# A change to a kernel

A Trainium2 kernel in raw Bass. Each change is traced through the code before it is run; then its result is given, and at the end why.

## The inputs

From the reference program:

~~~python
kernel_name = 'mk_seq_postln_d1_jaxref_r8_f0b7d1'
~~~

The reference program's inputs, by name, type and shape:

~~~text
L0_attn_w: float32 [16, 256, 128]
L0_attn_Wq: float32 [128, 128]
L0_attn_Wk: float32 [128, 128]
L0_attn_Wv: float32 [128, 128]
L0_attn_Wr: float32 [128, 128]
L0_attn_u_bias: float32 [16, 8]
L0_attn_v_bias: float32 [16, 8]
L0_ffn_Wg: float32 [128, 8]
L0_ffn_bg: float32 [8]
L0_ffn_W1: float32 [8, 128, 512]
L0_ffn_b1: float32 [8, 512]
L0_ffn_W2: float32 [8, 512, 128]
L0_ffn_b2: float32 [8, 128]
~~~

## The kernel

This version passes the check below. Parts that the changes do not touch are left out, as marked.

~~~python
from contextlib import ExitStack
import numpy as np
import concourse.bass as bass
from concourse import mybir
F32 = mybir.dt.float32
F32R = mybir.dt.float32r
ALU = mybir.AluOpType
ACT = mybir.ActivationFunctionType
AX = mybir.AxisListType
P = 128
B, L, D = 16, 256, 128
H = 16
DH = D // H
E, F = 8, 512
FC = F // P
TOK = B * L
SCALE = 1.0 / float(np.sqrt(np.float32(DH)))
EPS = 1e-5
NHI = 8
HALF = 2
LO = 16
SHIFT = HALF * LO
NREL = L + SHIFT
REL_PAD = 2 * L
GB = 2
NG = B // GB
STEP_TILES = 4
UNIT_STEPS = LO // STEP_TILES
PAIR = 2
PAIRS = H // PAIR
PAIR_UNITS = PAIR * HALF
PAIR_STEPS = PAIR_UNITS * UNIT_STEPS
# ... lines 33 to 38 stand in the diff
TAIL = PV_LAG + 1
TILES = TOK // P
CHUNK = 512
CHUNKS = TOK // CHUNK
CT = CHUNK // P
HN = E * FC
def attention_moe_kernel(nc, w_tok, wT, WqT, WkT, WvT, WrT, u_bias, v_bias, sin_low, sin_up, ident_in, earlier_in,
                         sel_in, Wg, bg, W1, b1T, W2, b2, out):
    with ExitStack() as whole:
        def sem(name):
            return whole.enter_context(nc.semaphore(name))
        def alloc(stack, name, shape, dt=F32):
            return stack.enter_context(nc.sbuf_tensor(name, shape, dt))
        def psum(stack, name, shape):
            return stack.enter_context(nc.psum_tensor(name, shape, F32))
# ... lines 54 to 64 stand in the diff
        q_key = alloc(att, "q_key", [P, HALF, 2, NHI, B, LO], F32R)
        keys = alloc(att, "keys", [P, PAIR, 2, L], F32R)
        rel = alloc(att, "rel", [P, PAIR, 2, NREL], F32R)
# ... lines 68 to 82 left out
        rel_stored = sem("rel_stored")
        C_LOADS = 9
        STORES = 6
        with ExitStack() as st:
            wT_sb = attn[:].rearrange("p t d -> p (t d)")
            wq_sb = alloc(st, "wq_sb", [P, D])
            wk_sb = alloc(st, "wk_sb", [P, D])
# ... lines 90 to 92 left out
            bias = alloc(st, "bias", [P, 4])
            rel_stage = alloc(st, "rel_stage", [P, 2, 2, REL_PAD], F32R)
# ... lines 95 to 97 left out
            stage_rel = alloc(st, "stage_rel", [P, 2, 2, 2, HALF, NHI, GB, LO], F32R)
            stage_q = alloc(st, "stage_q", [P, 2, HALF, GB, 2, P], F32R)
            stage_k = alloc(st, "stage_k", [P, 2, GB, 2, L], F32R)
            rel_ps = psum(st, "rel_ps", [P, 2, REL_PAD])
            q_ps = psum(st, "q_ps", [P, 2, CHUNK])
            k_ps = psum(st, "k_ps", [P, 2, CHUNK])
            v_ps = psum(st, "v_ps", [P, 2, CT, D])
            block = st.enter_context(nc.Block())
            def rel_view(slot, up, half):
                start = half * LO + up
                return full_v[:, slot, :, start:start + L].rearrange("p b (h x) -> p h b x", x=SHIFT)[:, :, :, 0:LO]
            def key_view(slot, half):
                return full_u[:, slot].rearrange("p b (h a l) -> p b h a l", h=NHI, a=HALF)[:, :, :, half, :]
            @block.sync
            def _(sp):
                sp.dma_start(wq_sb[:], WqT).then_inc(c_loaded, 16)
                sp.dma_start(bias[:, 0:1], u_bias).then_inc(c_loaded, 16)
                sp.dma_start(bias[:, 1:2], v_bias).then_inc(c_loaded, 16)
# ... lines 116 to 119 left out
                sp.dma_start(sins[:, 1, :], sin_up).then_inc(c_loaded, 16)
                sp.dma_start(ident[:], ident_in).then_inc(c_loaded, 16)
                for c in range(4):
# ... lines 123 to 130 stand in the diff
                    sp.wait_ge(low_done, c + 1)
                    for up in range(2):
                        for part in range(2):
                            sp.dma_start(
                                q_rel_dram[:, :, :, up, part, c * GB * LO:(c + 1) * GB * LO].rearrange(
                                    "p a b x -> p (a b) x"),
                                stage_rel[:, slot, up, part].bitcast(F32).rearrange(
# ... lines 138 to 140 left out
                        stage_q[:, slot].bitcast(F32).rearrange("p a b l x -> p a (b l x)")).then_inc(stored[slot], 16)
                    sp.dma_start(
                        key_dram[:, c * GB:(c + 1) * GB, :].rearrange("p b x -> p (b x)"),
# ... lines 144 to 150 stand in the diff
                for c in range(NG):
                    slot = c % 2
                    if c % 2 == 0:
                        pe.wait_ge(wt_loaded[c // 2], 16)
                    cols = wT_sb[:, c * CHUNK:(c + 1) * CHUNK]
# ... lines 156 to 163 left out
                    for t in range(CT):
                        last = nc.tensor.matmul(v_ps[:, slot, t, :], cols[:, t * P:(t + 1) * P], wv_sb[:],
                                                start=True, stop=True)
                    last.then_inc(v_done, 1)
                    if c == 0:
                        for up in range(2):
                            last = nc.tensor.matmul(rel_ps[:, up, :], wr_sb[:], sins[:, up, :], start=True, stop=True)
                        last.then_inc(rel_done, 1)
            @block.scalar
            def _(act):
                act.wait_ge(biases_scaled, 1)
                for c in range(NG):
# ... lines 176 to 182 left out
                    nc.scalar.activation(full_v[:, slot, :, 0:L], src, ACT.Identity,
                                         bias=bias[:, 3:4], scale=SCALE).then_inc(q_full, 1)
                    act.wait_ge(k_done, c + 1)
                    nc.scalar.copy(full_k[:, slot], k_ps[:, slot, :].rearrange("p (b i) -> p b i", b=GB)).then_inc(
# ... lines 187 to 195 left out
                    nc.scalar.copy(stage_k[:, slot, :, 0, :], full_k[:, slot]).then_inc(high_done, 1)
                    if c == 0:
                        act.wait_ge(rel_done, 1)
                        nc.scalar.copy(rel_stage[:, :, 0, :], rel_ps[:]).then_inc(rel_high, 1)
            @block.vector
            def _(dve):
# ... lines 202 to 204 left out
                nc.vector.tensor_scalar(bias[:, 2:4], bias[:, 0:2], SCALE, None, ALU.mult).then_inc(biases_scaled, 1)
                for c in range(NG):
# ... lines 207 to 211 left out
                    for up in range(2):
                        for half in range(HALF):
                            nc.vector.tensor_tensor(stage_rel[:, slot, up, 1, half], rel_view(slot, up, half),
                                                    stage_rel[:, slot, up, 0, half].bitcast(F32), ALU.subtract)
                    for half in range(HALF):
                        low = stage_q[:, slot, half, :, 1, :].rearrange("p b (h l) -> p b h l", h=NHI)
                        high = stage_q[:, slot, half, :, 0, :].bitcast(F32).rearrange("p b (h l) -> p b h l", h=NHI)
                        nc.vector.tensor_tensor(low, key_view(slot, half), high, ALU.subtract)
                    nc.vector.tensor_tensor(stage_k[:, slot, :, 1, :], full_k[:, slot],
                                            stage_k[:, slot, :, 0, :].bitcast(F32),
                                            ALU.subtract).then_inc(low_done, 1)
                    if c == 0:
                        dve.wait_ge(rel_high, 1)
                        nc.vector.tensor_tensor(rel_stage[:, :, 1, :], rel_ps[:],
                                                rel_stage[:, :, 0, :].bitcast(F32),
                                                ALU.subtract).then_inc(rel_low, 1)
# ... lines 228 to 232 left out
        head_loaded = [sem(f"head_loaded{i}") for i in range(PAIR)]
        x_loaded = sem("x_loaded")
        scores_done = sem("scores_done")
# ... lines 236 to 262 stand in the diff
                    step(0, k, k)
                with eng.Fori(1, PAIRS) as pair:
                    for k in range(PAIR_STEPS):
# ... lines 266 to 271 stand in the diff
                    for k in range(PAIR_UNITS):
                        hd = k // HALF
                        half = k % HALF
                        rows = bass.ds(pair * (PAIR * DH) + hd * DH, DH)
                        if not (first and k < 2):
                            sp.wait_ge(scores_done, pair * PAIR_STEPS + (k - 1) * UNIT_STEPS)
                        if half == 0:
# ... lines 279 to 291 stand in the diff
                                q_rel[r:r + 2 * DH, half, :, hi].bitcast(F32).rearrange("p a b x -> p a (b x)"),
                                q_rel_dram[rows, half, hi].rearrange("d u a x -> d u (a x)")).then_inc(
                                    q_loaded[half], 16)
                        for b in range(B):
                            sp.dma_start(
                                q_key[b * DH:(b + 1) * DH, half, :, :, b].bitcast(F32).rearrange(
                                    "p a h x -> p (a h) x"),
                                q_key_dram[rows, half, b].rearrange("d (a x) -> d a x", x=LO)).then_inc(
# ... lines 300 to 319 stand in the diff
            @block.tensor
            def _(pe):
                def scores(pair, k, at):
                    unit = k // UNIT_STEPS
                    half = unit % HALF
                    hd = unit // HALF
                    if k % UNIT_STEPS == 0:
                        pe.wait_ge(q_loaded[half], pair * (PAIR * Q_LOADED) + (unit // HALF + 1) * Q_LOADED)
                        if half == 0:
                            pe.wait_ge(head_loaded[hd], pair * HEAD_LOADED + HEAD_LOADED)
                    if at >= 2:
                        pe.wait_ge(exp_done, pair * PAIR_STEPS + (k - 1))
                    for t in range(STEP_TILES):
                        lo = (k % UNIT_STEPS) * STEP_TILES + t
                        start = SHIFT - 1 - (half * LO + lo)
                        q_r = [q_rel[:, half, x, :, :, lo].rearrange("p h b -> p (h b)") for x in range(2)]
                        r = [rel[:, hd, x, start:start + L] for x in range(2)]
# ... lines 337 to 342 stand in the diff
                        nc.tensor.matmul(o, q_k[0], ks[0], start=False, stop=False)
# ... lines 344 to 356 stand in the diff
                    q = v % UNIT_STEPS
# ... lines 358 to 380 stand in the diff
                                                           probs[:, (k - 1) % 2, 2 * c + t, jh * P:(jh + 1) * P],
                                                           ident[:])
                        last.then_inc(turned, 1)
# ... lines 384 to 390 stand in the diff
                    if 1 <= at <= STEPS:
                        turn_probs(pair, k, at)
                each_step(pe, step)
            @block.vector
            def _(dve):
                def step(pair, k, at):
                    if at < STEPS:
                        dve.wait_ge(scores_done, pair * PAIR_STEPS + (k + 1))
                        nc.vector.tensor_reduce(neg_max[:, k % 2, :], s_ps[:, k % 2], axis=AX.X, op=ALU.max,
                                                negate=True).then_inc(max_done, 1)
                    if 1 <= at <= STEPS:
# ... lines 402 to 418 stand in the diff
                        dst = attn[:].rearrange("p (b a) d -> p b a d", a=HALF)[:, :, n % HALF, head_cols]
                        nc.vector.tensor_tensor(dst, sums[:, :, 0:DH], recip[:].unsqueeze(2).to_broadcast([P, B, DH]),
                                                ALU.mult).then_inc(o_scaled, 1)
                each_step(dve, step)
            @block.scalar
            def _(act):
                def step(pair, k, at):
                    if at < STEPS:
                        act.wait_ge(max_done, pair * PAIR_STEPS + (k + 1))
                        if at >= 2:
                            act.wait_ge(turned, pair * (2 * PAIR_STEPS) + 2 * (k - 1))
                        for t in range(STEP_TILES):
# ... lines 431 to 441 stand in the diff
        more_loaded = sem("more_loaded")
        chain = sem("chain")
        var_ready = sem("var_ready")
        root_done = sem("root_done")
        normed = sem("normed")
        x_turned = sem("x_turned")
        x_high = sem("x_high")
# ... lines 449 to 454 stand in the diff
        gates_split = sem("gates_split")
        g_turned = sem("g_turned")
# ... lines 457 to 462 stand in the diff
        xh = alloc(ffn, "xh", [P, TOK], F32R)
        xl = alloc(ffn, "xl", [P, TOK], F32R)
        gT = alloc(ffn, "gT", [2 * E, TOK], F32R)
        sel = alloc(ffn, "sel", [2 * E, E, P], F32R)
# ... lines 467 to 472 stand in the diff
            earlier = alloc(st, "earlier", [P, E * E])
            stats = alloc(st, "stats", [P, TILES, 6])
            mv = alloc(st, "mv", [P, TILES, 2])
            var = alloc(st, "var", [P, TILES])
            root = alloc(st, "root", [P, TILES])
            rstd = alloc(st, "rstd", [P, TILES])
            xfull = alloc(st, "xfull", [P, 2, CT, P])
# ... lines 480 to 487 stand in the diff
            l_ps = psum(st, "l_ps", [P, 512])
            g_ps = psum(st, "g_ps", [2 * E, 2, CHUNK])
# ... lines 490 to 496 stand in the diff
                sp.dma_start(sel_raw[:], sel_in).then_inc(more_loaded, 16)
# ... lines 498 to 507 stand in the diff
                def link(ins):
# ... lines 509 to 515 stand in the diff
                link(last)
                for t in range(TILES):
                    last = nc.vector.bn_aggr(mv[:, t, :], stats[:, t, :])
                link(last)
                nc.vector.tensor_scalar(var[:], mv[:, :, 1], EPS, None, ALU.add).then_inc(var_ready, 1)
                dve.wait_ge(root_done, 1)
                link(nc.vector.reciprocal(rstd[:], root[:]))
                for t in range(TILES):
                    nc.vector.tensor_scalar(x_sb[:, t, :], attn[:, t, :], mv[:, t, 0:1], rstd[:, t:t + 1],
                                            ALU.subtract, ALU.mult).then_inc(normed, 1)
# ... lines 526 to 528 left out
                for c in range(CHUNKS):
                    dve.wait_ge(x_high, c + 1)
                    dve.wait_ge(x_copied, c + 1)
                    cols = slice(c * CHUNK, (c + 1) * CHUNK)
                    nc.vector.tensor_tensor(xl[:, cols], xfull[:, c % 2].rearrange("p a b -> p (a b)"),
                                            xh[:, cols].bitcast(F32), ALU.subtract).then_inc(x_low, 1)
                dve.wait_ge(logits_done, CHUNKS)
                link(nc.vector.tensor_tensor(logit[:], l_ps[:, 0:TILES * E].rearrange("p (t e) -> p t e", e=E),
                                             bg_sb[:].unsqueeze(1).to_broadcast([P, TILES, E]), ALU.add))
                link(nc.vector.tensor_reduce(red[:, 0], logit[:], axis=AX.X, op=ALU.max))
                nc.vector.tensor_tensor(logit[:], logit[:], red[:, 0].unsqueeze(2).to_broadcast([P, TILES, E]),
                                        ALU.subtract).then_inc(shifted, 1)
                dve.wait_ge(exp_gates, 1)
                link(nc.vector.tensor_reduce(red[:, 1], gate[:], axis=AX.X, op=ALU.add))
                link(nc.vector.reciprocal(red[:, 2], red[:, 1]))
                link(nc.vector.tensor_tensor(gate[:], gate[:], red[:, 2].unsqueeze(2).to_broadcast([P, TILES, E]),
                                             ALU.mult))
                for e in range(E):
                    mine = gate[:, :, e:e + 1].to_broadcast([P, TILES, E])
# ... lines 548 to 559 stand in the diff
                                        ALU.subtract).then_inc(gates_split, 1)
            @block.scalar
            def _(act):
                act.wait_ge(var_ready, 1)
                nc.scalar.activation(root[:], var[:], ACT.Sqrt).then_inc(root_done, 1)
                for c in range(CHUNKS):
# ... lines 566 to 569 left out
                    nc.scalar.copy(xh[:, c * CHUNK:(c + 1) * CHUNK],
                                   xt_ps[:, c % 4].rearrange("p a b -> p (a b)")).then_inc(x_high, 1)
                    nc.scalar.copy(xfull[:, c % 2], xt_ps[:, c % 4]).then_inc(x_copied, 1)
                act.wait_ge(shifted, 1)
                nc.scalar.activation(gate[:], logit[:], ACT.Exp).then_inc(exp_gates, 1)
                for c in range(CHUNKS):
                    act.wait_ge(g_turned, c + 1)
                    nc.scalar.copy(gT[:, c * CHUNK:(c + 1) * CHUNK], g_ps[:, c % 2, :]).then_inc(g_copied, 1)
            @block.tensor
            def _(pe):
                def logits(c):
                    pe.wait_ge(x_copied, c + 1)
                    for t in range(CT):
                        n = c * CT + t
                        last = nc.tensor.matmul(l_ps[:, n * E:(n + 1) * E], xfull[:, c % 2, t, :], wg_sb[:],
                                                start=True, stop=True)
                    last.then_inc(logits_done, 1)
                pe.wait_ge(more_loaded, 16 * MORE)
                for c in range(CHUNKS):
# ... lines 589 to 592 left out
                    for t in range(CT):
                        last = nc.tensor.transpose(xt_ps[:, c % 4, t, :], x_sb[:, CT * c + t, :], ident[:])
                    last.then_inc(x_turned, 1)
# ... lines 596 to 599 left out
                for c in range(CHUNKS):
                    if c >= 2:
                        pe.wait_ge(g_copied, c - 1)
                    for t in range(CT):
                        last = nc.tensor.transpose(g_ps[:, c % 2, t * P:(t + 1) * P],
# ... lines 605 to 611 stand in the diff
        bias_spread = sem("bias_spread")
        acc_begun = sem("acc_begun")
        y_done = sem("y_done")
# ... lines 615 to 617 left out
        y_read = sem("y_read")
        chain4 = sem("chain4")
        var4 = sem("var4")
# ... lines 621 to 631 stand in the diff
            z_sb = alloc(st, "z_sb", [P, CT, D])
            out_sb = alloc(st, "out_sb", [P, 2, CT, D])
            stats4 = alloc(st, "stats4", [P, CT, 6])
# ... lines 635 to 639 left out
            h_ps = psum(st, "h_ps", [P, 4, CHUNK])
            y_ps = psum(st, "y_ps", [P, 2, CHUNK])
            spread_ps = psum(st, "spread_ps", [P, CHUNK])
            yt_ps = psum(st, "yt_ps", [P, CT, P])
# ... lines 644 to 652 left out
            def _(pe):
                def turn(c, s):
# ... lines 655 to 657 left out
                    for t in range(CT):
                        last = nc.tensor.transpose(yt_ps[:, t, :], acc[:, 1 - s, t * P:(t + 1) * P], ident[:])
                    last.then_inc(y_turned, 1)
                def chunk(pair, s, before, now):
# ... lines 662 to 665 left out
                    cols = bass.ds(c * CHUNK, CHUNK)
                    for n in range(HN + LAGH):
                        if n < HN:
# ... lines 669 to 675 stand in the diff
                                pe.wait_ge(acc_begun, c + 1)
                            elif n % FC == 2:
                                pe.wait_ge(gate_read, c * E + e)
                            o = h_ps[:, n % 4, :]
                            nc.tensor.matmul(o, w1h[:, e, part], xh[:, cols], start=True, stop=False)
                            nc.tensor.matmul(o, w1h[:, e, part], xl[:, cols], start=False, stop=False)
                            nc.tensor.matmul(o, w1l[:, e, part], xh[:, cols], start=False,
# ... lines 683 to 686 left out
                            if n % FC == 2:
                                nc.tensor.matmul(spread_ps[:], sel[:, e, :], gT[:, cols], start=True,
                                                 stop=True).then_inc(gate_spread, 1)
# ... lines 690 to 700 stand in the diff
                each_chunk(pe, chunk)
            @block.scalar
            def _(act):
# ... lines 704 to 706 left out
                def chunk(pair, s, before, now):
# ... lines 708 to 714 left out
                    nc.scalar.copy(acc[:, s, :], spread_ps[:]).then_inc(acc_begun, 1)
                    for n in range(HN):
                        e = n // FC
# ... lines 718 to 725 stand in the diff
                                act.wait_ge(y_gated, c * E + (e - 1))
                            nc.scalar.copy(gate_sb[:, e % 2, :], spread_ps[:]).then_inc(gate_read, 1)
                        if n == OUT_AT + 8 and before:
# ... lines 729 to 731 left out
            def _(dve):
                def finish(c, s):
                    link = (c - 1) * LINKS
                    dve.wait_ge(y_turned, c)
                    nc.vector.tensor_tensor(z_sb[:], yt_ps[:], x_sb[:, bass.ds((c - 1) * CT, CT), :],
                                            ALU.add).then_inc(y_read, 1)
                    dve.wait_ge(y_read, c)
                    for t in range(CT):
                        last = nc.vector.bn_stats(stats4[:, t, :], z_sb[:, t, :])
                    last.then_inc(chain4, 1)
                    dve.wait_ge(chain4, link + 1)
                    nc.vector.memset(pause[:], 0.0)
                    for t in range(CT):
                        last = nc.vector.bn_aggr(mv4[:, t, :], stats4[:, t, :])
                    last.then_inc(chain4, 1)
                    dve.wait_ge(chain4, link + 2)
                    nc.vector.tensor_scalar(var_sb[:], mv4[:, :, 1], EPS, None, ALU.add).then_inc(var4, 1)
                def scale(pair, c, s):
                    link = (c - 1) * LINKS
                    dve.wait_ge(root4, c)
                    nc.vector.reciprocal(rstd_sb[:], root_sb[:]).then_inc(chain4, 1)
                    dve.wait_ge(chain4, link + 3)
                    if not isinstance(c, int) or c > 2:
                        dve.wait_ge(out_stored[0], pair * 16)
                    for t in range(CT):
                        last = nc.vector.tensor_scalar(out_sb[:, 1 - s, t, :], z_sb[:, t, :], mv4[:, t, 0:1],
                                                       rstd_sb[:, t:t + 1], ALU.subtract, ALU.mult)
                    last.then_inc(out_ready, 1)
                def chunk(pair, s, before, now):
                    c = pair * 2 + s
                    if not now:
# ... lines 763 to 769 stand in the diff
                            dve.wait_ge(acc_added, c * E + (e - 1))
                        nc.vector.tensor_tensor(gated[:, e % 2, :], y_ps[:, e % 2, :], gate_sb[:, e % 2, :],
                                                ALU.mult).then_inc(y_gated, 1)
                        if e == 3 and before:
                            finish(c, s)
                        if e == 5 and before:
                            scale(pair, c, s)
                each_chunk(dve, chunk)
            @block.gpsimd
            def _(pool):
                def chunk(pair, s, before, now):
# ... lines 781 to 788 stand in the diff
                        nc.gpsimd.tensor_tensor(acc[:, s, :], acc[:, s, :], gated[:, e % 2, :],
                                                ALU.add).then_inc(acc_added, 1)
# ... lines 791 to 801 left out
        ffn.close()
def sinusoids():
    inv = np.float32(1.0) / np.float32(10000.0) ** (np.arange(0, D, 2, dtype=np.float32) / np.float32(D))
    ang = np.arange(-(L - 1), L, dtype=np.float32)[:, None] * inv[None, :].astype(np.float32)
    emb = np.zeros((2 * L - 1, D), np.float32)
    emb[:, 0::2] = np.sin(ang)
    emb[:, 1::2] = np.cos(ang)
    low = np.zeros((D, REL_PAD), np.float32)
    up = np.zeros((D, REL_PAD), np.float32)
    low[:, 0:L] = emb.T[:, L - 1:2 * L - 1]
    up[:, L + 1:2 * L - 1] = emb.T[:, 0:L - 2]
    return low, up
def kernel(L0_attn_w, L0_attn_Wq, L0_attn_Wk, L0_attn_Wv, L0_attn_Wr, L0_attn_u_bias, L0_attn_v_bias, L0_ffn_Wg,
# ... lines 815 to 818 left out
    low, up = sinusoids()
# ... lines 820 to 851 left out
~~~

## The check

Each version is built for the chip and then run in the instruction-level simulator with its race detector on. The run must end, and the outputs must be finite and agree with the reference within bounds. A version can fail by a data race, a semaphore race, a deadlock, NaN or inf, wrong values, a read of memory that it has not written, or a refusal by the build. The simulator fills memory that was never written with NaN and refuses most reads of bytes that still belong to an earlier tile.

## Change 1, to the kernel above

~~~diff
--- before.py
+++ after.py
@@ -33,6 +33,7 @@
 STEPS = PAIRS * PAIR_STEPS
 VG = 4
 VQ = B // VG
+VE = DH + 1
 VW = 32
 PV_LAG = UNIT_STEPS + 1
 OUT_LAG = 2 * UNIT_STEPS + 1
@@ -54,11 +55,10 @@
         q_rel_dram = nc.dram_tensor("q_rel_dram", [D, HALF, NHI, 2, 2, B * LO], F32).ap()
         q_key_dram = nc.dram_tensor("q_key_dram", [D, HALF, B, 2 * P], F32).ap()
         key_dram = nc.dram_tensor("key_dram", [D, B, 2 * L], F32).ap()
-        rel_dram = nc.dram_tensor("rel_dram", [D, 2, 2, REL_PAD], F32).ap()
+        rel_dram = nc.dram_tensor("rel_dram", [NHI, D, 2, 2, NREL], F32).ap()
         attn = alloc(whole, "attn", [P, TILES, D])
         x_sb = alloc(whole, "x_sb", [P, TILES, D])
         ident = alloc(whole, "ident", [P, P])
-        w2_sb = alloc(whole, "w2_sb", [P, E, FC, D])
         att = ExitStack()
         v_all = alloc(att, "v_all", [P, TILES, H, DH + 1])
         q_rel = alloc(att, "q_rel", [P, HALF, 2, NHI, B, LO], F32R)
@@ -123,8 +123,11 @@
                     part = slice(c * 1024, (c + 1) * 1024)
                     sp.dma_start(wT_sb[:, part], wT[:, part]).then_inc(wt_loaded[c], 16)
                 sp.wait_ge(rel_low, 1)
-                sp.dma_start(rel_dram.rearrange("p a b x -> p (a b x)"),
-                             rel_stage[:].bitcast(F32).rearrange("p a b x -> p (a b x)")).then_inc(rel_stored, 16)
+                for hi in range(NHI):
+                    first_col = L - SHIFT - SHIFT * hi
+                    sp.dma_start(rel_dram[hi].rearrange("p a b x -> p (a b) x"),
+                                 rel_stage[:].bitcast(F32).rearrange("p a b x -> p (a b) x")[
+                                     :, :, first_col:first_col + NREL]).then_inc(rel_stored, 16)
                 for c in range(NG):
                     slot = c % 2
                     sp.wait_ge(high_done, c + 1)
@@ -144,7 +147,7 @@
                         stage_k[:, slot].bitcast(F32).rearrange("p b l x -> p (b l x)")).then_inc(stored[slot], 16)
                 for slot in range(2):
                     sp.wait_ge(stored[slot], 16 * STORES * (NG // 2))
-                sp.wait_ge(rel_stored, 16)
+                sp.wait_ge(rel_stored, 16 * NHI)
             @block.tensor
             def _(pe):
                 pe.wait_ge(c_loaded, 16 * C_LOADS)
@@ -236,27 +239,34 @@
         max_done = sem("max_done")
         exp_done = sem("exp_done")
         turned = sem("turned")
-        turned_copied = sem("turned_copied")
         pv_done = sem("pv_done")
         o_copied = sem("o_copied")
         o_turned = sem("o_turned")
         recip_done = sem("recip_done")
         o_scaled = sem("o_scaled")
         v_padded = sem("v_padded")
+        v_high = sem("v_high")
         v_ready = sem("v_ready")
+        turned_high = sem("turned_high")
+        turned_low = sem("turned_low")
+        low_moved = sem("low_moved")
+        summed = sem("summed")
         Q_LOADED = 16 * (NHI + B)
-        HEAD_LOADED = 16 * (NHI + 1)
+        HEAD_LOADED = 16 * 2
         with ExitStack() as st:
-            probsT = alloc(st, "probsT", [P, 2, 2, NHI, B, LO])
+            probsT = alloc(st, "probsT", [P, 2, 2, 2, NHI, B, LO], F32R)
             probs = alloc(st, "probs", [P, 2, STEP_TILES, L])
-            v_head = alloc(st, "v_head", [P, PAIR, TILES, VW])
-            o_sb = alloc(st, "o_sb", [P, VQ, P])
+            v_head = alloc(st, "v_head", [P, PAIR, TILES, VW], F32R)
+            v_full = alloc(st, "v_full", [P, TILES, VE])
+            o_sb = alloc(st, "o_sb", [VW, VG, P])
             neg_max = alloc(st, "neg_max", [P, 2, STEP_TILES])
+            low_sums = alloc(st, "low_sums", [P, B, VE])
+            sums = alloc(st, "sums", [P, B, VE])
             recip = alloc(st, "recip", [P, B])
             s_ps = psum(st, "s_ps", [P, 2, STEP_TILES, L])
             t_ps = psum(st, "t_ps", [P, 2, 2, 2, P])
-            o_ps = psum(st, "o_ps", [P, VQ, P])
-            ot_ps = psum(st, "ot_ps", [P, VQ, VG, VW])
+            o_ps = psum(st, "o_ps", [VW, VG, P])
+            ot_ps = psum(st, "ot_ps", [P, B, VW])
             block = st.enter_context(nc.Block())
             def each_step(eng, step):
                 for k in range(PAIR_STEPS):
@@ -266,6 +276,10 @@
                         step(pair, k, PAIR_STEPS + k)
                 for k in range(TAIL):
                     step(PAIRS, k, STEPS + k)
+            def turned_views(unit, v, c):
+                lo = (v % UNIT_STEPS) * STEP_TILES + 2 * c
+                return [probsT[:, unit % 2, part, :, :, :, lo:lo + 2].rearrange("p j h b t -> p t j (h b)")
+                        for part in range(2)]
             @block.sync
             def _(sp):
                 def load_pair(pair, first):
@@ -279,13 +293,10 @@
                             sp.dma_start(
                                 keys[:, hd].bitcast(F32).rearrange("p a x -> p (a x)"),
                                 key_dram[rows].rearrange("d b x -> b d x")).then_inc(head_loaded[hd], 16)
-                            for hi in range(NHI):
-                                r = hi * 2 * DH
-                                first_col = L - SHIFT - SHIFT * hi
-                                sp.dma_start(
-                                    rel[r:r + 2 * DH, hd].bitcast(F32),
-                                    rel_dram[rows, :, :, first_col:first_col + NREL].rearrange(
-                                        "d u a x -> (d u) a x")).then_inc(head_loaded[hd], 16)
+                            sp.dma_start(
+                                rel[:, hd].bitcast(F32).rearrange("p a x -> p (a x)"),
+                                rel_dram[:, rows].rearrange("h d u a x -> h (d u) (a x)")).then_inc(
+                                    head_loaded[hd], 16)
                         for hi in range(NHI):
                             r = hi * 2 * DH
                             sp.dma_start(
@@ -300,20 +311,25 @@
                                     q_loaded[half], 16)
                 load_pair(0, True)
                 sp.dma_start(x_sb[:], w_tok.rearrange("t p d -> p t d")).then_inc(x_loaded, 16)
-                sp.dma_start(w2_sb[:], W2.rearrange("e (c p) d -> p e c d", p=P)).then_inc(x_loaded, 16)
                 with sp.Fori(1, PAIRS) as pair:
                     load_pair(pair, False)
             @block.gpsimd
             def _(pool):
-                nc.gpsimd.memset(v_head[:], 0.0).then_inc(v_padded, 1)
+                nc.gpsimd.memset(v_head[:].bitcast(F32), 0.0).then_inc(v_padded, 1)
                 pool.wait_ge(v_padded, 1)
                 def values(pair, first):
                     for hd in range(PAIR):
                         if not first:
                             pool.wait_ge(pv_done, pair * PAIR_STEPS + (hd - 1) * HALF * UNIT_STEPS)
-                        nc.gpsimd.tensor_copy(v_head[:, hd, :, 0:DH + 1],
-                                              v_all[:, :, bass.ds(pair * PAIR + hd, 1), :].rearrange(
-                                                  "p t h d -> p t (h d)")).then_inc(v_ready, 1)
+                        if not (first and hd == 0):
+                            pool.wait_ge(v_ready, pair * PAIR + hd)
+                        full = v_all[:, :, bass.ds(pair * PAIR + hd, 1), :].rearrange("p t h d -> p t (h d)")
+                        nc.gpsimd.tensor_copy(v_head[:, hd, :, 0:VE], full)
+                        nc.gpsimd.tensor_copy(v_full[:], full).then_inc(v_high, 1)
+                        pool.wait_ge(v_high, pair * PAIR + (hd + 1))
+                        nc.gpsimd.tensor_tensor(v_head[:, hd, :, VE:2 * VE], v_full[:],
+                                                v_head[:, hd, :, 0:VE].bitcast(F32),
+                                                ALU.subtract).then_inc(v_ready, 1)
                 values(0, True)
                 with pool.Fori(1, PAIRS) as pair:
                     values(pair, False)
@@ -337,6 +353,8 @@
                         q_k = [q_key[:, half, x, :, :, lo].rearrange("p h b -> p (h b)") for x in range(2)]
                         ks = [keys[:, hd, x, :] for x in range(2)]
                         o = s_ps[:, k % 2, t, :]
+                        if t == STEP_TILES - 1 and at > PV_LAG:
+                            await_out(pair, k, at)
                         nc.tensor.matmul(o, q_r[0], r[0], start=True, stop=False)
                         nc.tensor.matmul(o, q_r[0], r[1], start=False, stop=False)
                         nc.tensor.matmul(o, q_r[1], r[0], start=False, stop=False)
@@ -344,13 +362,15 @@
                         nc.tensor.matmul(o, q_k[0], ks[1], start=False, stop=False)
                         last = nc.tensor.matmul(o, q_k[1], ks[0], start=False, stop=True)
                     last.then_inc(scores_done, 1)
+                def await_out(pair, k, at):
+                    v = k - PV_LAG - 1
+                    pe.wait_ge(o_copied, pair * PAIR_STEPS + (v + 1))
+                    if v % UNIT_STEPS == 0 and at > PV_LAG + UNIT_STEPS:
+                        pe.wait_ge(o_scaled, pair * PAIR_UNITS + v // UNIT_STEPS)
                 def turn_out(pair, k, at):
-                    n = (k - OUT_LAG) // UNIT_STEPS
-                    pe.wait_ge(o_copied, pair * PAIR_UNITS + (n + 1))
-                    if at > OUT_LAG:
-                        pe.wait_ge(o_scaled, pair * PAIR_UNITS + n)
-                    for q in range(VQ):
-                        last = nc.tensor.transpose(ot_ps[:, q].rearrange("p g e -> p (g e)"), o_sb[:, q], ident[:])
+                    q = (k - PV_LAG - 1) % UNIT_STEPS
+                    for g in range(VG):
+                        last = nc.tensor.transpose(ot_ps[:, q * VG + g, :], o_sb[:, g, :], ident[0:VW, 0:VW])
                     last.then_inc(o_turned, 1)
                 def values(pair, k, at):
                     v = k - PV_LAG
@@ -358,23 +378,22 @@
                     unit = v // UNIT_STEPS
                     hd = (unit // HALF) % PAIR
                     if q == 0:
-                        pe.wait_ge(turned_copied, pair * (2 * PAIR_STEPS) + 2 * (v + UNIT_STEPS))
+                        pe.wait_ge(turned_low, pair * (2 * PAIR_STEPS) + 2 * (v + UNIT_STEPS))
                         pe.wait_ge(v_ready, pair * PAIR + (unit // HALF + 1))
-                        if at >= PV_LAG + UNIT_STEPS:
-                            pe.wait_ge(o_copied, pair * PAIR_UNITS + unit)
+                    if at > PV_LAG:
+                        pe.wait_ge(o_copied, pair * PAIR_STEPS + v)
                     for g in range(VG):
                         b = q * VG + g
-                        for jh in range(2):
-                            last = nc.tensor.matmul(
-                                o_ps[g * VW:(g + 1) * VW, q, :], v_head[:, hd, 2 * b + jh, :],
-                                probsT[:, unit % 2, jh, :, b, :],
-                                start=jh == 0, stop=jh == 1)
+                        for n in range(4):
+                            part, jh = n // 2, n % 2
+                            last = nc.tensor.matmul(o_ps[:, g, :], v_head[:, hd, 2 * b + jh, :],
+                                                    probsT[:, unit % 2, part, jh, :, b, :], start=n == 0, stop=n == 3)
                     last.then_inc(pv_done, 1)
                 def turn_probs(pair, k, at):
                     pe.wait_ge(exp_done, pair * PAIR_STEPS + k)
                     for c in range(2):
                         if at >= 2:
-                            pe.wait_ge(turned_copied, pair * (2 * PAIR_STEPS) + (2 * (k - 1) + c - 1))
+                            pe.wait_ge(turned_low, pair * (2 * PAIR_STEPS) + (2 * (k - 1) + c - 1))
                         for t in range(2):
                             for jh in range(2):
                                 last = nc.tensor.transpose(t_ps[:, c, t, jh, :],
@@ -384,7 +403,9 @@
                 def step(pair, k, at):
                     if at < STEPS:
                         scores(pair, k, at)
-                    if at >= OUT_LAG and (k - OUT_LAG) % UNIT_STEPS == 0:
+                    if PV_LAG < at <= STEPS + PV_LAG:
+                        if at >= STEPS:
+                            await_out(pair, k, at)
                         turn_out(pair, k, at)
                     if PV_LAG <= at < STEPS + PV_LAG:
                         values(pair, k, at)
@@ -402,17 +423,17 @@
                         v = k - 1
                         unit = v // UNIT_STEPS
                         for c in range(2):
-                            if v % UNIT_STEPS == 0 and c == 0 and at > 2 * UNIT_STEPS:
-                                dve.wait_ge(pv_done, pair * PAIR_STEPS + (unit - 1) * UNIT_STEPS)
-                            dve.wait_ge(turned, pair * (2 * PAIR_STEPS) + (2 * v + c + 1))
-                            lo = (v % UNIT_STEPS) * STEP_TILES + 2 * c
-                            nc.vector.tensor_copy(
-                                probsT[:, unit % 2, :, :, :, lo:lo + 2].rearrange("p j h b t -> p t j (h b)"),
-                                t_ps[:, c]).then_inc(turned_copied, 1)
+                            dve.wait_ge(turned_high, pair * (2 * PAIR_STEPS) + (2 * v + c + 1))
+                            high, low = turned_views(unit, v, c)
+                            nc.vector.tensor_tensor(low, t_ps[:, c],
+                                                    high.bitcast(F32), ALU.subtract).then_inc(turned_low, 1)
                     if at >= OUT_LAG and (k - OUT_LAG) % UNIT_STEPS == 0:
                         n = (k - OUT_LAG) // UNIT_STEPS
-                        dve.wait_ge(o_turned, pair * PAIR_UNITS + (n + 1))
-                        sums = ot_ps[:].rearrange("p q g e -> p (q g) e")
+                        dve.wait_ge(o_turned, pair * PAIR_STEPS + (n + 1) * UNIT_STEPS)
+                        nc.vector.tensor_copy(low_sums[:], ot_ps[:, :, VE:2 * VE]).then_inc(low_moved, 1)
+                        dve.wait_ge(low_moved, pair * PAIR_UNITS + (n + 1))
+                        nc.vector.tensor_tensor(sums[:], ot_ps[:, :, 0:VE], low_sums[:], ALU.add).then_inc(summed, 1)
+                        dve.wait_ge(summed, pair * PAIR_UNITS + (n + 1))
                         nc.vector.reciprocal(recip[:], sums[:, :, DH]).then_inc(recip_done, 1)
                         dve.wait_ge(recip_done, pair * PAIR_UNITS + (n + 1))
                         head_cols = bass.ds(pair * (PAIR * DH) + (n // HALF) * DH, DH)
@@ -431,11 +452,20 @@
                             last = nc.scalar.activation(probs[:, k % 2, t, :], s_ps[:, k % 2, t, :], ACT.Exp,
                                                         bias=neg_max[:, k % 2, t:t + 1], scale=1.0)
                         last.then_inc(exp_done, 1)
-                    if at >= 2 * UNIT_STEPS and k % UNIT_STEPS == 0:
-                        n = k // UNIT_STEPS - 2
-                        act.wait_ge(pv_done, pair * PAIR_STEPS + (n + 1) * UNIT_STEPS)
-                        if at > 2 * UNIT_STEPS:
-                            act.wait_ge(o_turned, pair * PAIR_UNITS + n)
+                    if 1 <= at <= STEPS:
+                        v = k - 1
+                        unit = v // UNIT_STEPS
+                        for c in range(2):
+                            if v % UNIT_STEPS == 0 and c == 0 and at > 2 * UNIT_STEPS:
+                                act.wait_ge(pv_done, pair * PAIR_STEPS + (unit - 1) * UNIT_STEPS)
+                            act.wait_ge(turned, pair * (2 * PAIR_STEPS) + (2 * v + c + 1))
+                            high, low = turned_views(unit, v, c)
+                            nc.scalar.copy(high, t_ps[:, c]).then_inc(turned_high, 1)
+                    if PV_LAG <= at < STEPS + PV_LAG:
+                        v = k - PV_LAG
+                        act.wait_ge(pv_done, pair * PAIR_STEPS + (v + 1))
+                        if at > PV_LAG:
+                            act.wait_ge(o_turned, pair * PAIR_STEPS + v)
                         nc.scalar.copy(o_sb[:], o_ps[:]).then_inc(o_copied, 1)
                 each_step(act, step)
         att.close()
@@ -449,6 +479,8 @@
         x_low = sem("x_low")
         x_copied = sem("x_copied")
         w1_high = sem("w1_high")
+        w2_loaded = sem("w2_loaded")
+        w2_high = sem("w2_high")
         logits_done = sem("logits_done")
         shifted = sem("shifted")
         exp_gates = sem("exp_gates")
@@ -457,6 +489,8 @@
         g_copied = sem("g_copied")
         MORE = 7
         ffn = ExitStack()
+        w2h = alloc(ffn, "w2h", [P, E, FC, D], F32R)
+        w2l = alloc(ffn, "w2l", [P, E, FC, D], F32R)
         w1h = alloc(ffn, "w1h", [P, E, F], F32R)
         w1l = alloc(ffn, "w1l", [P, E, F], F32R)
         b1_sb = alloc(ffn, "b1_sb", [P, HN])
@@ -467,6 +501,7 @@
         b2_sb = alloc(ffn, "b2_sb", [2 * E, D])
         with ExitStack() as st:
             w1_sb = alloc(st, "w1_sb", [P, E, F])
+            w2_sb = alloc(st, "w2_sb", [P, E, FC, D])
             sel_raw = alloc(st, "sel_raw", [2 * E, E, P])
             wg_sb = alloc(st, "wg_sb", [P, E])
             bg_sb = alloc(st, "bg_sb", [P, E])
@@ -480,8 +515,8 @@
             logit = alloc(st, "logit", [P, TILES, E])
             gate = alloc(st, "gate", [P, TILES, E])
             red = alloc(st, "red", [P, 3, TILES])
-            above = alloc(st, "above", [P, TILES, E, E])
-            equal = alloc(st, "equal", [P, TILES, E, E])
+            above = attn[:, :, 0:E * E].rearrange("p t (a b) -> p t a b", a=E)
+            equal = attn[:, :, E * E:2 * E * E].rearrange("p t (a b) -> p t a b", a=E)
             rank = alloc(st, "rank", [P, TILES, E])
             gate_split = alloc(st, "gate_split", [P, TILES, E, 2])
             xt_ps = psum(st, "xt_ps", [P, 4, CT, P])
@@ -490,7 +525,7 @@
             block = st.enter_context(nc.Block())
             @block.sync
             def _(sp):
-                sp.wait_ge(x_loaded, 32)
+                sp.wait_ge(x_loaded, 16)
                 sp.dma_start(wg_sb[:], Wg).then_inc(more_loaded, 16)
                 sp.dma_start(bg_sb[:], bg.partition_broadcast(P)).then_inc(more_loaded, 16)
                 sp.dma_start(earlier[:], earlier_in).then_inc(more_loaded, 16)
@@ -498,10 +533,15 @@
                 sp.dma_start(b1_sb[:], b1T).then_inc(more_loaded, 16)
                 sp.dma_start(b2_sb[:], b2).then_inc(more_loaded, 16)
                 sp.dma_start(w1_sb[:], W1.rearrange("e d f -> d e f")).then_inc(more_loaded, 16)
+                sp.dma_start(w2_sb[:], W2.rearrange("e (c p) d -> p e c d", p=P)).then_inc(w2_loaded, 16)
             @block.gpsimd
             def _(pool):
                 pool.wait_ge(w1_high, 1)
                 nc.gpsimd.tensor_tensor(w1l[:], w1_sb[:], w1h[:].bitcast(F32), ALU.subtract)
+                pool.wait_ge(w2_loaded, 16)
+                nc.gpsimd.tensor_copy(w2h[:], w2_sb[:]).then_inc(w2_high, 1)
+                pool.wait_ge(w2_high, 1)
+                nc.gpsimd.tensor_tensor(w2l[:], w2_sb[:], w2h[:].bitcast(F32), ALU.subtract)
             @block.vector
             def _(dve):
                 links = [0]
@@ -509,7 +549,7 @@
                     links[0] += 1
                     ins.then_inc(chain, 1)
                     dve.wait_ge(chain, links[0])
-                dve.wait_ge(x_loaded, 32)
+                dve.wait_ge(x_loaded, 16)
                 link(nc.vector.tensor_tensor(attn[:], attn[:], x_sb[:], ALU.add))
                 for t in range(TILES):
                     last = nc.vector.bn_stats(stats[:, t, :], attn[:, t, :])
@@ -548,12 +588,12 @@
                     nc.vector.tensor_tensor(above[:, :, e, :], gate[:], mine, ALU.is_gt)
                     last = nc.vector.tensor_tensor(equal[:, :, e, :], gate[:], mine, ALU.is_equal)
                 link(last)
-                equal_flat = equal[:].rearrange("p t a b -> p t (a b)")
+                equal_flat = attn[:, :, E * E:2 * E * E]
                 link(nc.vector.tensor_tensor(equal_flat, equal_flat,
                                              earlier[:].unsqueeze(1).to_broadcast([P, TILES, E * E]), ALU.mult))
-                link(nc.vector.tensor_tensor(equal_flat, equal_flat, above[:].rearrange("p t a b -> p t (a b)"),
+                link(nc.vector.tensor_tensor(equal_flat, equal_flat, attn[:, :, 0:E * E],
                                              ALU.add))
-                link(nc.vector.tensor_reduce(rank[:], equal[:], axis=AX.X, op=ALU.add))
+                link(nc.vector.tensor_reduce(rank[:], equal, axis=AX.X, op=ALU.add))
                 link(nc.vector.scalar_tensor_tensor(gate[:], rank[:], 2.0, gate[:], ALU.is_lt, ALU.mult))
                 link(nc.vector.tensor_copy(gate_split[:, :, :, 0].bitcast(F32R), gate[:]))
                 nc.vector.tensor_tensor(gate_split[:, :, :, 1], gate[:], gate_split[:, :, :, 0],
@@ -605,7 +645,9 @@
                                                    gate_split[:, CT * c + t].rearrange("p e l -> p (e l)"), ident[:])
                     last.then_inc(g_turned, 1)
         h_done = sem("h_done")
-        h_relu = sem("h_relu")
+        h_high_done = sem("h_high_done")
+        h_full_done = sem("h_full_done")
+        h_low_done = sem("h_low_done")
         h_used = sem("h_used")
         gate_spread = sem("gate_spread")
         gate_read = sem("gate_read")
@@ -621,11 +663,13 @@
         root4 = sem("root4")
         out_ready = sem("out_ready")
         out_stored = [sem(f"out_stored{i}") for i in range(2)]
-        LAGH = 2
+        LAGH = 3
         OUT_AT = 12
         LINKS = 3
         with ExitStack() as st:
-            h_sb = alloc(st, "h_sb", [P, 4, CHUNK])
+            h_full = alloc(st, "h_full", [P, 2, CHUNK])
+            h_high = alloc(st, "h_high", [P, 4, CHUNK], F32R)
+            h_low = alloc(st, "h_low", [P, 4, CHUNK], F32R)
             gate_sb = alloc(st, "gate_sb", [P, 2, CHUNK])
             gated = alloc(st, "gated", [P, 2, CHUNK])
             acc = alloc(st, "acc", [P, 2, CHUNK])
@@ -669,7 +713,7 @@
                             e = n // FC
                             part = slice((n % FC) * P, (n % FC + 1) * P)
                             if before or n >= 4:
-                                pe.wait_ge(h_relu, c * HN + (n - 3))
+                                pe.wait_ge(h_full_done, c * HN + (n - 3))
                             if n == 0 and before:
                                 pe.wait_ge(gate_read, c * E)
                             if n == 2:
@@ -690,11 +734,15 @@
                         if n >= LAGH:
                             m = n - LAGH
                             e = m // FC
-                            pe.wait_ge(h_relu, c * HN + (m + 1))
+                            pe.wait_ge(h_low_done, c * HN + (m + 1))
                             if m % FC == 0 and (before or e >= 2):
                                 pe.wait_ge(y_gated, c * E + (e - 1))
-                            last = nc.tensor.matmul(y_ps[:, e % 2, :], w2_sb[:, e, m % FC, :], h_sb[:, m % 4, :],
-                                                    start=m % FC == 0, stop=m % FC == FC - 1)
+                            o = y_ps[:, e % 2, :]
+                            nc.tensor.matmul(o, w2h[:, e, m % FC, :], h_high[:, m % 4, :], start=m % FC == 0,
+                                             stop=False)
+                            nc.tensor.matmul(o, w2l[:, e, m % FC, :], h_high[:, m % 4, :], start=False, stop=False)
+                            last = nc.tensor.matmul(o, w2h[:, e, m % FC, :], h_low[:, m % 4, :], start=False,
+                                                    stop=m % FC == FC - 1)
                             last.then_inc(h_used, 1)
                         if n == OUT_AT and before:
                             turn(c, s)
@@ -718,8 +766,8 @@
                         act.wait_ge(h_done, c * HN + (n + 1))
                         if before or n >= 4:
                             act.wait_ge(h_used, c * HN + (n - 3))
-                        nc.scalar.activation(h_sb[:, n % 4, :], h_ps[:, n % 4, :], ACT.Relu,
-                                             bias=b1_sb[:, n:n + 1], scale=1.0).then_inc(h_relu, 1)
+                        nc.scalar.activation(h_high[:, n % 4, :], h_ps[:, n % 4, :], ACT.Relu,
+                                             bias=b1_sb[:, n:n + 1], scale=1.0).then_inc(h_high_done, 1)
                         if n % FC == 3:
                             act.wait_ge(gate_spread, c * E + (e + 1))
                             if before or e >= 2:
@@ -763,7 +811,16 @@
                         finish(c, s)
                         scale(pair, c, s)
                         return
-                    for e in range(E):
+                    for n in range(HN + FC):
+                        if n < HN:
+                            dve.wait_ge(h_high_done, c * HN + (n + 1))
+                            if before or n >= 2:
+                                dve.wait_ge(h_low_done, c * HN + (n - 1))
+                            nc.vector.tensor_scalar(h_full[:, n % 2, :], h_ps[:, n % 4, :], b1_sb[:, n:n + 1], 0.0,
+                                                    ALU.add, ALU.max).then_inc(h_full_done, 1)
+                        if n % FC != FC - 1 or n < FC:
+                            continue
+                        e = n // FC - 1
                         dve.wait_ge(h_used, c * HN + FC * (e + 1))
                         dve.wait_ge(gate_read, c * E + (e + 1))
                         if before or e >= 2:
@@ -781,8 +838,19 @@
                     c = pair * 2 + s
                     if not now:
                         return
-                    pool.wait_ge(acc_begun, c + 1)
-                    for e in range(E):
+                    for n in range(HN + FC):
+                        if n < HN:
+                            pool.wait_ge(h_full_done, c * HN + (n + 1))
+                            if before or n >= 4:
+                                pool.wait_ge(h_used, c * HN + (n - 3))
+                            nc.gpsimd.tensor_tensor(h_low[:, n % 4, :], h_full[:, n % 2, :],
+                                                    h_high[:, n % 4, :].bitcast(F32),
+                                                    ALU.subtract).then_inc(h_low_done, 1)
+                        if n == FC:
+                            pool.wait_ge(acc_begun, c + 1)
+                        if n % FC != FC - 1 or n < FC:
+                            continue
+                        e = n // FC - 1
                         pool.wait_ge(y_gated, c * E + (e + 1))
                         if before or e:
                             pool.wait_ge(acc_added, c * E + e)
~~~

### Trace

1. Hunks in order.
 - `VE = DH + 1` = 9. `rel_dram` becomes [NHI, D, 2, 2, NREL]. `w2_sb` leaves the whole-kernel stack.
 - `rel_stage` is stored by 8 DMAs; `rel_stored` waits for 128.
 - Attention: new semaphores; `probsT` doubles and becomes F32R; new `v_full`, `low_sums`, `sums`; `o_sb`, `o_ps` and `ot_ps` are reshaped.
 - One `rel` load per head, HEAD_LOADED 32. Pool splits V.
 - PE: `await_out`, `turn_out` per step, `values` with 4 matmuls per group. DVE makes low parts and adds the sums; ACT makes high parts and copies `o_ps` each step.
 - Second stage: `w2h`, `w2l`, `w2_sb`; `x_loaded` 16; `above`/`equal` alias `attn`.
 - Third stage: `h_full`, `h_high`, `h_low`, LAGH 3, and interleaved loops on DVE and Pool.

2. Relative table. For hi=0, `first_col` = 224 and the end is 512; for hi=7 it is 0 to 288. Both lie inside REL_PAD = 512. The load `"h d u a x -> h (d u) (a x)"` gives [8,16,576] against 128×576. Strides d=1152 and u=576 merge, as do a=288 and x=1. Partition hi*16+2d+u equals the old `r` plus `(d u)`. Two DMAs (keys, rel) raise `head_loaded` by 32 per pair, matching `pair * HEAD_LOADED + HEAD_LOADED`. The store's eight increments total 128, the count waited for.

3. Attention space, in bytes per partition. Kept: attn 16384, x_sb 16384, ident 512, v_all 18432, q_rel 32768, q_key 32768, keys 4096, rel 4608; sum 125952. Block: probsT 65536, probs 8192, v_head 8192, v_full 1152, o_sb 2048, neg_max 32, low_sums 576, sums 576, recip 64; sum 86368. The total is 212320. The Trainium skill's SBUF page gives about 208 KiB usable, 212992, so 672 remain. Lines 68 to 82 are left out; the names used later that lack a definition there are semaphores, but this cannot be confirmed. On the printed lines it fits. PSUM: s_ps 4 banks, t_ps 2, o_ps 1, ot_ps 1, exactly 8.

4. V on Pool. Is every byte PE reads written? The memset covers `v_head`; columns 0:9 receive the high part and 9:18 the low. The subtract waits on `v_high`, raised by the second copy. The skill's GPSIMD page says each core serves its own 16 partitions of each instruction in turn, so the first copy is behind that increment on the same partitions. `v_full` reuse waits `v_ready >= pair*2+hd`. For pair 1, hd 0, `pv_done >= 8` covers head 0 of pair 0, which is values 0 to 7. All closed.

5. Turned probabilities. Item i=2v+c uses t_ps bank c. PE waits `turned_low` >= i-1, so item i-2 is consumed. ACT copies high after `turned`; DVE reads the same bank only after `turned_high`. ACT and DVE therefore never share a bank at once. At v=8, unit 2, ACT waits `pv_done >= 4`, which covers unit 0, the last reader of that slot. `values` for unit u waits `turned_low` >= 2(4u+4), the whole unit, and low follows high.

6. O path. Values v run at step v+5, ACT copies in the same step, and `turn_out` runs at v+6. At at=6, `await_out` waits `o_copied >= 1`, raised by ACT step 5 after PE step 5. The ACT copy of v waits `o_turned >= v`, so `o_sb` is free. `values` waits `o_copied >= v`, so `o_ps` is free. At at=10, v=4, PE waits `o_scaled >= 1`; DVE scales unit 0 at step 9 after `o_turned >= 4`, raised by PE step 9. There is no cycle. In the tail, at=133: v=127 is turned, DVE has k=5, n=-1, and waits 8*16+0=128, exactly the total. TAIL = 6 covers it.

7. Could the four groups in the `o_ps` bank clear one another? Each start clears the bank's bits, but group g finishes all four matmuls before g+1 starts, and the skill's PSUM page says data is kept. Columns 0:9 hold v_high·(high+low) and 9:18 hold v_low·(high+low), so their sum is right, denominator included. The transpose takes 32×128 with a 32×32 identity into [128,32]: legal. DVE's `sums` add has one PSUM input and one SBUF input. Its read of `low_sums` waits on `low_moved`, and the later reads of `sums` wait on `summed`. `sums` is rewritten only after PE has passed `o_scaled`.

8. Second stage. Space: 33280 kept, 119424 in ffn, 48192 in the block; 200896 fits. `w2_loaded` guards the copy and `w2_high` the subtract. `x_loaded` now has one DMA, 16, and both printed waits agree. Is `attn` live when `above` lands on it? Its last reader is the normalising loop into `x_sb`; DVE then waits `logits_done`, whose matmuls need transposed `x_sb`. Dead by then, and both halves are fully written before being read. `gate_split` does not use it.

9. Third stage, slots. PE rewrites h_ps[n%4] after `h_full_done >= n-3`, item n-4; DVE's read follows `h_high_done`, so ACT is finished as well. h_full[n%2] waits `h_low_done >= n-1`, item n-2. ACT's h_high and Pool's h_low wait `h_used >= n-3`, item n-4. PE's item m waits `h_low_done >= m+1`, which follows high and full through the chain. `b1_sb` is a pointer scalar with a 0.0 immediate, reproducing the ReLU.

10. Third stage, cycles. DVE n=7, e=0, needs `h_used >= 4`; PE raises it at n=6, needing low 4 and full 3, already issued. PE n=11 needs `y_gated >= 1`, from DVE n=7. Pool n=11 does low 11 and then waits `y_gated >= 2`; DVE n=11 needs `h_used` 8 (PE n=10, low 8) and does not need Pool's add. DVE n=15, e=2, needs acc_added 1, from Pool n=7. DVE n=19 runs `finish`, using the turn PE issues at n=12; ACT n=20 then takes the root. Last trip, n=35, e=7: `h_used >= 32` comes from PE n=34. Next chunk: PE's h matmuls may run ahead, but item 0 of y waits for Pool's new low, after the old e=7 add. No cycle. Banks: h 4, y 2, spread 1, yt 1.

11. Is the F32 zero fill of an F32R operand acceptable? Zeros carry no excess mantissa, and q_rel is likewise filled through an F32 bitcast; that does not prove how the builder treats a memset, and the Trainium skill does not say.

12. No fault is found. What remains is the 672-byte margin and the zero fill, either of which would be a build refusal. The riskiest new access is PE's rewrite of `ot_ps` against DVE's two reads; `pe.wait_ge(o_scaled, pair * PAIR_UNITS + v // UNIT_STEPS)` closes it. The forecast is a pass.

Verdict before the run: it passes the check (chance of passing: 78 in 100).

### Result

The version passed the check.

## Why change 1 passed

A near version was refused by the build:

~~~text
AssertionError: ran out of SBUF while allocating tensor sums (dt.float32[128, 16, 9]); need 576B, have 0B (base=229344, top=229344)
  line 914, in kernel: attention_moe_kernel(nc, *args, out)
  line 264, in attention_moe_kernel: sums = alloc(st, "sums", [P, B, VE])
  line 52, in alloc: return stack.enter_context(nc.sbuf_tensor(name, shape, dt))
~~~

From that version to this one:

~~~diff
--- before.py
+++ after.py
@@ -258,5 +258,5 @@
             probs = alloc(st, "probs", [P, 2, STEP_TILES, L])
             v_head = alloc(st, "v_head", [P, PAIR, TILES, VW], F32R)
-            v_full = alloc(st, "v_full", [P, PAIR, TILES, VE])
+            v_full = alloc(st, "v_full", [P, TILES, VE])
             o_sb = alloc(st, "o_sb", [VW, VG, P])
             neg_max = alloc(st, "neg_max", [P, 2, STEP_TILES])
@@ -322,9 +322,11 @@
                         if not first:
                             pool.wait_ge(pv_done, pair * PAIR_STEPS + (hd - 1) * HALF * UNIT_STEPS)
+                        if not (first and hd == 0):
+                            pool.wait_ge(v_ready, pair * PAIR + hd)
                         full = v_all[:, :, bass.ds(pair * PAIR + hd, 1), :].rearrange("p t h d -> p t (h d)")
                         nc.gpsimd.tensor_copy(v_head[:, hd, :, 0:VE], full)
-                        nc.gpsimd.tensor_copy(v_full[:, hd], full).then_inc(v_high, 1)
+                        nc.gpsimd.tensor_copy(v_full[:], full).then_inc(v_high, 1)
                         pool.wait_ge(v_high, pair * PAIR + (hd + 1))
-                        nc.gpsimd.tensor_tensor(v_head[:, hd, :, VE:2 * VE], v_full[:, hd],
+                        nc.gpsimd.tensor_tensor(v_head[:, hd, :, VE:2 * VE], v_full[:],
                                                 v_head[:, hd, :, 0:VE].bitcast(F32),
                                                 ALU.subtract).then_inc(v_ready, 1)
~~~

The tightest place is SBUF in the attention block. The near version held `v_full` as `[P, PAIR, TILES, VE]`, 2304 bytes per partition. The printed tensors up to `low_sums` then come to 212832 bytes, and the message gives `have 0B` at `base=229344, top=229344` when `sums` asks for 576; `recip` would ask for 64 more. The rule comes from the message: the allocator refuses a tensor that would pass its top.

This version has `v_full = alloc(st, "v_full", [P, TILES, VE])`, 1152 bytes. The 1152 saved cover the missing 640 and leave 512.

One buffer must now serve both heads, so a new overwrite appears: the copy for the next head could replace `v_full` before the subtract has read it. `pool.wait_ge(v_ready, pair * PAIR + hd)` orders that copy after the previous subtract, whose `then_inc(v_ready, 1)` it counts. In the two-slot version the `pv_done` wait stood in for this on each slot's reuse. What the checker says with one slot and no `v_ready` wait is not run.

The other new hand-offs hold too: `await_out` waits `o_copied` and `o_scaled` before `o_sb` is read or `ot_ps` rewritten, and `turned_high` and `turned_low` keep ACT and DVE out of one `t_ps` bank.

The trace in hindsight. The forecast was right. Step 3 decided it, adding up the block that the near version overflowed; step 4 closed the cost of the smaller `v_full`. Step 3's "so 672 remain" is false, and step 12 repeats "672-byte margin": the message's full top against 212832 printed bytes leaves 212832 for these tensors, not 212992, so 212320 leaves 512. The left-out lines 68 to 82 were rightly marked as unseen. Step 8 rests partly on left-out waits around the transposes and on the left-out calls of `logits`. Step 11's doubt is settled for the build and simulator: the zero fill through `bitcast(F32)` is accepted. The pass settles nothing about the chip.

To carry over. When a change adds tensors to a nearly full SBUF block, add up every byte; when a buffer is cut from two slots to one to fit, check that its next write waits for its last reader, as `v_ready` does here.
